# A change to a kernel

A Trainium2 kernel in raw Bass. Each change is traced through the code before it is run; then its result is given, and at the end why.

## The inputs

From the reference program:

~~~python
kernel_name = 'mk_perceiver_d1_seqx_r4_4cc269'
~~~

The reference program's inputs, by name, type and shape:

~~~text
x: float32 [8, 64, 512]
ctx_2048: float32 [8, 1601, 512]
L0_xattn_ln_w: float32 [512]
L0_xattn_ln_b: float32 [512]
L0_xattn_wq: float32 [2048, 512]
L0_xattn_wq_scale: float32 []
L0_xattn_q_in_scale: float32 [512]
L0_xattn_wqx: float32 [2048, 512]
L0_xattn_wqx_scale: float32 []
L0_xattn_qx_in_scale: float32 [512]
L0_xattn_wk: float32 [1024, 512]
L0_xattn_wk_scale: float32 []
L0_xattn_k_in_scale: float32 [512]
L0_xattn_wv: float32 [1024, 512]
L0_xattn_wv_scale: float32 []
L0_xattn_v_in_scale: float32 [512]
L0_xattn_w_kv_x: float32 [2048, 512]
L0_xattn_qln_w: float32 [128]
L0_xattn_qln_b: float32 [128]
L0_xattn_kln_w: float32 [128]
L0_xattn_kln_b: float32 [128]
L0_xattn_qxln_w: float32 [128]
L0_xattn_qxln_b: float32 [128]
L0_xattn_kxln_w: float32 [128]
L0_xattn_kxln_b: float32 [128]
L0_xattn_wproj: float32 [512, 4096]
L0_xattn_proj_w_scale: float32 []
L0_xattn_proj_in_scale: float32 []
L0_xattn_proj_smooth: float32 [4096]
L0_attn_w_qkv: float32 [512, 8192]
L0_attn_w_z: float32 [512, 4096]
L0_attn_w_b: float32 [512, 32]
L0_attn_w_a: float32 [512, 32]
L0_attn_conv_w: float32 [8192, 4]
L0_attn_dt_bias: float32 [32]
L0_attn_a_log: float32 [32]
L0_attn_norm_w: float32 [128]
L0_attn_w_out: float32 [4096, 512]
L0_ffn_gate_w: float32 [8, 512]
L0_ffn_w1: float32 [8, 1024, 512]
L0_ffn_w2: float32 [8, 512, 1024]
L0_ffn_w3: float32 [8, 1024, 512]
~~~

## The kernel

This version passes the check below. Parts that the changes do not touch are left out, as marked.

~~~python
import numpy as np
import concourse.bass as bass
from concourse import mybir
from contextlib import ExitStack
fp32 = mybir.dt.float32
f32r = mybir.dt.float32r
bf16 = mybir.dt.bfloat16
u16 = mybir.dt.uint16
ALU = mybir.AluOpType
ACT = mybir.ActivationFunctionType
AX = mybir.AxisListType
NB, SC, D = 8, 1601, 512
# ... lines 13 to 19 left out
KIND = (0, 0, 0, 0, 1, 1, 1, 1, 2, 2, 3, 3)
# ... lines 21 to 31 left out
class Again:
    def __init__(self, sem, base):
        self.sem, self.base = sem, base
    def at(self, n):
        return self.sem, self.base + n
def program(nc, x_in, vec_in, row_in, const_in, wattn_in, wk_in, wv_in, ctxt_in, ctxr_in, ctxn_in, wproj_in,
            wqkv_in, wz_in, wba_in, wout_in, gate_in, route_in, spare_in, moe_in, out):
    top = ExitStack()
    with top:
# ... lines 41 to 46 left out
        def dram(name, shape):
            return nc.dram_tensor(name, shape, fp32, kind="Internal").ap()
# ... lines 49 to 64 left out
        mv = lnw[:, 192:256].rearrange("p (i g k) -> p i g k", i=4, g=8)
        nv, rs, nmr = (lnw[:, 256 + 32 * k:288 + 32 * k].rearrange("p (i g) -> p i g", i=4) for k in range(3))
        half = sb("half", [128, 16])
# ... lines 68 to 78 left out
        vs, cs, ts = Steps(dv_step), Steps(ac_step), Steps(pe_step)
        d_x, d_vec, d_row, d_cst = sem("d_x"), sem("d_vec"), sem("d_row"), sem("d_cst")
        consts_set = sem("consts_set")
# ... lines 82 to 89 left out
        sb1 = stack_sb(s1)
        x0 = sb1("x0", [128, 4, 512])
        lnT = sb1("lnT", [128, 4, 512])
        yb1, eb1, mb1 = (sb1(n, [128, 4, 512], bf16) for n in ("yb", "eb", "mb"))
        tq1 = sb1("tq", [128, 4, 512])
        xq = sb1("xq", [128, 2, 4, 512], f32r)
        wraw, wh, wl = (z.rearrange("p (s c n) -> p s c n", s=2, c=4) for z in (wvf[:, :], whf[:, :], wlf[:, :]))
        qn = sb1("qn", [128, 2, 4, 512])
        qs = sb1("qs", [128, 8, NB, 2, 64])
        kk = sb1("kk", [128, 8, NB, 64])
        vv = sb1("vv", [128, 4, 8, 128])
        qxs = sb1("qxs", [128, 4, 512])
        bn1 = sb1("bn1", [128, 2, 16, 6])
        mv1 = sb1("mv1", [128, 2, 16, 2])
        nv1 = sb1("nv1", [128, 2, 16])
        rs1 = sb1("rs1", [128, 2, 16])
        nm1 = sb1("nm1", [128, 2, 16])
        pm = sb1("pm", [128, 2, 16, 64])
# ... lines 108 to 113 stand in the diff
        x_turned, lnT_done = sem("x_turned"), sem("lnT_done")
        quant_y, quant_x = sem("quant_y"), sem("quant_x")
        w_high, w_split = sem("w_high"), sem("w_split")
        proj = sem("proj")
        hn_var, hn_rs, hn_nm = sem("hn_var"), sem("hn_rs"), sem("hn_nm")
        hn_ac, hn_dv = sem("hn_ac"), sem("hn_dv")
        turned, heads_out, vv_out = sem("turned"), sem("heads_out"), sem("vv_out")
        def weight_load(sp, j):
            if j >= 2:
                sp.wait_ge(w_split, j - 1)
            sp.dma_start(wraw[:, j % 2, :, :], wattn_in[j]).then_inc(d_w[j % 2], 16)
        def s1_sp(sp):
# ... lines 126 to 128 left out
            sp.dma_start(cst[:, :, :], const_in).then_inc(d_cst, 16)
            for j in range(4):
                weight_load(sp, j)
            for j in range(12):
                if j + 4 < 12:
                    weight_load(sp, j + 4)
                if KIND[j] == 1:
                    for h in range(4):
                        hd, n = 4 * (j - 4) + h, 4 * (j - 4) + h
# ... lines 138 to 152 stand in the diff
        def quantize_first(dv, yb, eb, mb):
            t = vs(dv.tensor_scalar(yb[:, :, :], yb[:, :, :], 448.0, -448.0, ALU.min, ALU.max))
            dv.wait_ge(dv_step, t)
            t = vs(dv.tensor_scalar(eb[:, :, :].bitcast(u16), yb[:, :, :].bitcast(u16), 0x7F80, None, ALU.bitwise_and))
            dv.wait_ge(dv_step, t)
            return vs(dv.tensor_scalar(mb[:, :, :], eb[:, :, :], 2.0 ** -6, 1.5 * 2.0 ** 20, ALU.max, ALU.mult))
        def quantize_x_dv(dv, k, part, t):
            if part == 0:
                dv.wait_ge(quant_y, k + 1)
                return quantize_first(dv, yb1, eb1, mb1)
            if part == 1:
                dv.wait_ge(dv_step, t)
                return vs(dv.tensor_tensor(tq1[:, :, :], yb1[:, :, :], mb1[:, :, :], ALU.add))
            dv.wait_ge(dv_step, t)
            if k >= 2:
                dv.wait_ge(proj, 4 * (4 if k == 2 else 8))
            dv.tensor_tensor(xq[:, k % 2, :, :], tq1[:, :, :], mb1[:, :, :], ALU.subtract).then_inc(quant_x, 1)
            return t
# ... lines 171 to 180 stand in the diff
                dv.tensor_scalar(lnT[:, c, :], bank(c), vec[:, c:c + 1], vec[:, 4 + c:5 + c],
                                 ALU.mult, ALU.add).then_inc(lnT_done, 1)
            dv.reciprocal(rsc[:, 0:16], vec[:, 8:24]).then_inc(consts_set, 1)
            dv.reciprocal(rsc[:, 16:48], vec[:, 32:64]).then_inc(consts_set, 1)
            t = None
            for part in range(3):
                t = quantize_x_dv(dv, 0, part, t)
            dv.wait_ge(d_row, 16)
            for j in range(12):
                s, b0 = j % 2, 4 * (j % 2)
                wsc = row[:, 64 + KIND[j]:65 + KIND[j]]
                if KIND[j] < 3:
                    if j >= 2:
                        dv.wait_ge(hn_ac, j - 1)
                    for i in range(4):
                        dv.wait_ge(proj, 4 * j + i + 1)
                        for h in range(4):
                            tb = vs(dv.bn_stats(bn1[:, s, 4 * i + h, :], bank(b0 + i)[:, 128 * h:128 * h + 128]))
                    dv.wait_ge(dv_step, tb)
# ... lines 200 to 212 stand in the diff
                                            ALU.mult, ALU.mult).then_inc(hn_nm, 1)
                    if j >= 2:
                        dv.wait_ge(turned, 4 * (j - 2) + 4)
                    for i in range(2, 4):
                        for h in range(4):
                            m = 4 * i + h
# ... lines 219 to 260 stand in the diff
                        ac.wait_ge(turned, 4 * (j - 2) + 4)
                    for i in range(2):
                        for h in range(4):
                            m = 4 * i + h
# ... lines 265 to 270 stand in the diff
                        if kind == 0:
                            hd = 4 * j + h
                            dst = qs[:, hd // 2, :, hd % 2, :]
                        elif kind == 2:
                            dst = kk[:, 4 * (j - 8) + h, :, :]
                        else:
                            n = 4 * (j - 4) + h
                            dst = qxs[:, n % 4, :].rearrange("p (b s) -> p b s", b=NB)
                            if n >= 4:
                                ac.wait_ge(d_qx[n % 4], 16 * (n // 4))
# ... lines 281 to 286 stand in the diff
            po.tensor_tensor(wl[:, s, :, :], wraw[:, s, :, :], wh[:, s, :, :].bitcast(fp32),
# ... lines 288 to 313 stand in the diff
                    f = pe.matmul(bank(b0 + i), lhs, wl[:, s, c, :], start=False, stop=c == 3)
# ... lines 315 to 321 stand in the diff
                f.then_inc(x_turned, 1)
            project_pe(pe, 0)
            for j in range(12):
                if j + 1 < 12:
                    project_pe(pe, j + 1)
                if KIND[j] < 3:
                    s, b0 = j % 2, 4 * (j % 2)
                    pe.wait_ge(hn_ac, j + 1)
# ... lines 330 to 372 left out
        def s1b_sp(sp):
            sp.wait_ge(quant_x, 4)
# ... lines 375 to 391 left out
        def self_scores_pe(pe, i):
            if i == 0:
                pe.wait_ge(heads_out, 40)
                pe.wait_ge(vv_out, 8)
            else:
                pe.wait_ge(self_sub, i)
            for g in range(8):
                for b in range(2):
# ... lines 400 to 406 stand in the diff
                pe.wait_ge(self_co[0], i)
            for g in range(8):
# ... lines 409 to 414 stand in the diff
            for b in (1, 0):
                o = bank(4 + 2 * b, 2)
                for g in range(8):
                    f = pe.matmul(o[:, 128 * g:128 * g + 128], vv[64 * b:64 * b + 64, i, g, :],
                                  pT[64 * b:64 * b + 64, g, :], start=True, stop=True)
                f.then_inc(self_o, 1)
# ... lines 421 to 426 stand in the diff
        def self_max_dv(dv, i):
            s = i % 2
            am_ = am[:, s, :].rearrange("p (g b) -> p g b", g=8)
            dv.wait_ge(self_s, i + 1)
            t = vs(dv.tensor_reduce(am_, S, AX.X, ALU.max))
            dv.wait_ge(dv_step, t)
            if i >= 2:
                dv.wait_ge(self_turned, i - 1)
            dv.tensor_tensor(pm[:, s, :, :].rearrange("p (g b) t -> p g b t", g=8), S,
                             am_.unsqueeze(3).to_broadcast([128, 8, 2, 64]), ALU.subtract).then_inc(self_sub, 1)
        def self_sums_dv(dv, i):
            s = i % 2
            dv.wait_ge(self_exp, i + 1)
            t = vs(dv.tensor_reduce(asum[:, s, :], pm[:, s, :, :], AX.X, ALU.add))
            dv.wait_ge(dv_step, t)
            t = vs(dv.reciprocal(asum[:, s, :], asum[:, s, :]))
            dv.wait_ge(dv_step, t)
            dv.tensor_tensor(pm[:, s, :, :], pm[:, s, :, :], asum[:, s, :].unsqueeze(2).to_broadcast([128, 16, 64]),
                             ALU.mult).then_inc(self_p, 1)
# ... lines 446 to 450 left out
        def split_ctxt_ac(ac, n):
            w = TILES[n % 13][1]
            ac.wait_ge(d_ct[n % 3], 16 * (n // 3 + 1))
            if n >= 2:
                ac.wait_ge(kx_done, n - 1)
            ac.activation(cth[:, n % 2, :, 0:w], ctr[:, n % 3, :, 0:w], ACT.Copy).then_inc(ct_high, 1)
        def s1b_dv(dv):
            dv.wait_ge(proj, 48)
            self_max_dv(dv, 0)
            self_sums_dv(dv, 0)
# ... lines 461 to 474 stand in the diff
        def self_exp_ac(ac, i):
            ac.wait_ge(self_sub, i + 1)
            ac.activation(pm[:, i % 2, :, :], pm[:, i % 2, :, :], ACT.Exp, scale=SCALE).then_inc(self_exp, 1)
# ... lines 478 to 489 stand in the diff
                ac.activation(co[:, 0, :], bank(4, 2), ACT.Copy).then_inc(self_co[0], 1)
                if i == 0:
                    ac.wait_ge(d_wv, 16)
                ac.activation(wkh[:, i, :], wv[:, i, :], ACT.Copy).then_inc(wk_high, 1)
                if i == 2:
                    split_ctxt_ac(ac, 0)
                    split_ctxt_ac(ac, 1)
        kx_done, kx_var, kx_rs, kx_nm = sem("kx_done"), sem("kx_var"), sem("kx_rs"), sem("kx_nm")
# ... lines 498 to 699 left out
        def kx_stats_dv(dv, n):
# ... lines 701 to 707 left out
            for g in range(8):
                t = vs(dv.bn_aggr(mv[0:w, s, g, :], bns[0:w, s, g, :]))
            dv.wait_ge(dv_step, t)
            dv.tensor_scalar(nv[0:w, s, :], mv[0:w, s, :, 1], 1e-5, None, ALU.add).then_inc(kx_var, 1)
# ... lines 712 to 720 left out
        def kx_norm_dv(dv, n):
# ... lines 722 to 726 left out
            dv.scalar_tensor_tensor(nmr[0:w, s, :], mv[0:w, s, :, 0], -1.0, rs[0:w, s, :],
                                    ALU.mult, ALU.mult).then_inc(kx_nm, 1)
            kn_free(dv, n)
            for g in range(4, 8):
                f = dv.tensor_scalar(dst[0:w, g, :], src[:, 128 * g:128 * g + 128], mv[0:w, s, g, 0:1],
                                     rs[0:w, s, g:g + 1], ALU.subtract, ALU.mult)
# ... lines 733 to 739 left out
        def softmax_dv(dv, b, g):
# ... lines 741 to 744 left out
            dv.tensor_scalar(nb[:, s:s + 1], mx[:, s:s + 1], -SCALE, None, ALU.mult).then_inc(neg_max, 1)
        def rinv_dv(dv, b, g):
            s = g % 2
            dv.wait_ge(p_exp, 8 * b + g + 1)
            return vs(dv.reciprocal(rinv[:, s:s + 1], rsum[:, s:s + 1]))
# ... lines 750 to 758 left out
        def s3_dv(dv):
# ... lines 760 to 767 left out
            for b in range(NB):
# ... lines 769 to 787 left out
                dv.tensor_scalar(nb[:, 0:1], mx[:, 0:1], -SCALE, None, ALU.mult).then_inc(neg_max, 1)
                t_rinv = {0: rinv_dv(dv, b, 0)}
                split_ctxn_dv(dv, 13 * b + 12)
                for g in range(8):
# ... lines 792 to 808 left out
                    dv.tensor_scalar(pc[:, :], bank(6), rinv[:, g % 2:g % 2 + 1], None, ALU.mult).then_inc(pc_out, 1)
        def kx_norm_ac(ac, n):
# ... lines 811 to 816 left out
            for g in range(4):
                f = ac.activation(dst[0:w, g, :], src[:, 128 * g:128 * g + 128], ACT.Identity,
                                  scale=rs[0:w, s, g:g + 1], bias=nmr[0:w, s, g:g + 1])
            f.then_inc(kn_ac, 1)
        def k_out_ac(ac, n):
# ... lines 822 to 825 left out
            for p in range(2):
                ac.wait_ge(k_turned, 2 * n + p + 1)
                ac.activation(kf[:, 4 * p:4 * p + 4, o:o + w], bank(4 + p).rearrange("p (g t) -> p g t", g=4)[:, :, 0:w],
                              ACT.Identity, scale=vec[:, 30:31], bias=vec[:, 31:32]).then_inc(k_out, 1)
        def split_ctxn_ac(ac, n):
# ... lines 831 to 835 left out
            ac.activation(cnh[0:w, i, :], cnr[0:w, n % 2, :], ACT.Copy).then_inc(cn_high, 1)
        def p_exp_ac(ac, b, g):
# ... lines 838 to 845 left out
            ac.activation(pr[:, s, :], ps[:, 0:SC], ACT.Exp, scale=SCALE, bias=nb[:, s:s + 1],
                          accum_out=rsum[:, s:s + 1]).then_inc(p_exp, 1)
        def p_high_ac(ac, b, g, parts):
            m = 8 * b + g
            for w in parts:
# ... lines 851 to 856 left out
                ac.activation(pth[0:n, 4 * w:4 * w + q, :], src, ACT.Copy).then_inc(p_high, 1)
        def pcT_ac(ac, m):
# ... lines 859 to 861 left out
            ac.activation(pcT[:, :, :].rearrange("p c i -> p (c i)"), bank(7), ACT.Copy).then_inc(pcT_out, 1)
        def xo_ac(ac, m):
# ... lines 864 to 867 left out
            ac.activation(xo[:, s, :], bank(7)[:, 0:128], ACT.Copy).then_inc(xo_out, 1)
        def s3_ac(ac):
# ... lines 870 to 903 left out
                    p_high_ac(ac, b, g, (2, 3))
                    if g > 0:
                        pcT_ac(ac, m - 1)
                    if g == 7 and b + 1 < NB:
                        split_ctxt_ac(ac, 13 * b + 14)
                        split_ctxt_ac(ac, 13 * b + 15)
                    if g > 0:
                        xo_ac(ac, m - 1)
# ... lines 912 to 918 stand in the diff
                po.tensor_tensor(rs[0:w, s, :], nv[0:w, s, :], half[0:w, 0:8], ALU.pow).then_inc(kx_rs, 1)
        x = sb("x", [128, 4, 512])
        s3 = ExitStack()
        sb3 = stack_sb(s3)
        ca = sb3("ca", [128, 3, 4, 512])
        cq = sb3("cq", [128, 2, 4, 512], f32r)
        pw = sb3("pw", [128, 3, 4, 512])
        pwh = sb3("pwh", [128, 2, 4, 512], f32r)
# ... lines 927 to 948 left out
        def s4_ac(ac):
            for j in range(8):
# ... lines 951 to 953 left out
                for c in range(4):
                    f = ac.activation(yb3[:, c, :], ca[:, j % 3, c, :], ACT.Copy, scale=rsc[:, 16 + 4 * j + c:17 + 4 * j + c])
# ... lines 956 to 959 left out
                ac.activation(pwh[:, j % 2, :, :], pw[:, j % 3, :, :], ACT.Copy).then_inc(pw_high, 1)
# ... lines 961 to 983 left out
        def res_first_dv(dv, i, t):
# ... lines 985 to 987 left out
            t = vs(dv.bn_aggr(mv[:, i, 0, :], bns[:, i, 0, :]))
            dv.wait_ge(dv_step, t)
            dv.tensor_scalar(nv[:, i, 0:1], mv[:, i, 0, 1:2], 1e-5, None, ALU.add).then_inc(res_var, 1)
        def res_second_dv(dv, n, i, xn):
            dv.wait_ge(res_rs, 4 * n + i + 1)
            dv.tensor_scalar(xn[:, i, :], x[:, i, :], mv[:, i, 0, 0:1], rs[:, i, 0:1],
                             ALU.subtract, ALU.mult).then_inc(res_norm, 1)
        def res_po(po, n):
            for i in range(4):
                po.wait_ge(res_var, 4 * n + i + 1)
                po.tensor_tensor(rs[:, i, 0:1], nv[:, i, 0:1], half[:, 0:1], ALU.pow).then_inc(res_rs, 1)
# ... lines 999 to 1007 left out
        def halves_ac(ac, n, xh):
            for c in range(4):
                ac.wait_ge(res_turned, 4 * n + (4 if c == 0 else c + 1))
                ac.activation(xh[:, c, :], bank(c), ACT.Copy).then_inc(half_high, 1)
# ... lines 1012 to 1016 left out
        def s4_dv(dv):
            for j in range(8):
# ... lines 1019 to 1021 left out
                t = vs(dv.tensor_tensor(tq3[:, :, :], yb3[:, :, :], mb3[:, :, :], ALU.add))
# ... lines 1023 to 1026 left out
            t = vs(dv.tensor_tensor(psc[:, :], row[:, 68:69], row[:, 69:70], ALU.mult))
            dv.wait_ge(dv_step, t)
            dv.wait_ge(d_x, 32)
            for i in range(4):
                dv.wait_ge(attn_out, i + 1)
                t = vs(dv.scalar_tensor_tensor(x[:, i, :], bank(i), psc[:, 0:1], x[:, i, :], ALU.mult, ALU.add))
# ... lines 1033 to 1096 left out
        ba_turned, gate_exp, gate_add, gate_sp, g_sum = sem("ba_turned"), sem("gate_exp"), sem("gate_add"), sem("gate_sp"), sem("g_sum")
        g_done, ngc_out = sem("g_done"), sem("ngc_out")
        qkv_high, qkv_split, qkv_done = sem("qkv_high"), sem("qkv_split"), sem("qkv_done")
        tap0, conv_out, silu_out, cv_turned = sem("tap0"), sem("conv_out"), sem("silu_out"), sem("cv_turned")
        sq_out, sq_sum, vb_out = sem("sq_out"), sem("sq_sum"), sem("vb_out")
        rn_sqrt, rn_neg, norms_dv, g_turned, gT_out = sem("rn_sqrt"), sem("rn_neg"), sem("norms_dv"), sem("g_turned"), sem("gT_out")
        gz_split, gz_out = Again(self_o, 8), Again(self_pT, 4)
        d_gz = [Again(d_qx[2], 64), Again(d_qx[3], 64), Again(d_qb, 128)]
        d_qk, d_at = sems("d_qk", 4), sems("d_at", 4)
# ... lines 1106 to 1112 stand in the diff
        apC, apD, apA_out = Again(hn_nm, 10), Again(hn_ac, 10), Again(hn_dv, 10)
        apB_out, apC_out, apD_out = Again(turned, 40), Again(heads_out, 40), Again(vv_out, 8)
        rms_in, rms_out = Again(self_s, 4), Again(self_sub, 4)
        NPOS = 96
        def conv_of(s):
            return s if s < 32 else None if s % 2 == 0 else 32 + (s - 32) // 2
        def gate_of(s):
            return (s - 32) // 2 if s >= 32 and s % 2 == 0 else None
        def qkv_bank(s):
# ... lines 1122 to 1271 left out
        def core_load(sp, m):
# ... lines 1273 to 1275 left out
            elif m >= 2:
                former = 2 * m - 2 if m < 10 else 2 * m - 6
                sp.wait_ge(*at_out.at(former))
                sp.wait_ge(*kq_done.at(former))
# ... lines 1280 to 1284 left out
        def fetch(sp, n):
            sp.wait_ge(*d_z.at(16 * (n // 4 + 1)))
            sp.wait_ge(*zeroed.at(10))
# ... lines 1288 to 1292 left out
        def fetch_coupling(sp, n):
            sp.wait_ge(*zeroed.at(10))
# ... lines 1295 to 1354 left out
        def chunk_split_ac(ac, s):
# ... lines 1356 to 1358 left out
            ac.activation(wqh[:, s % 3, :, :], wr[:, s % 3, :, :], ACT.Copy).then_inc(qkv_high, 1)
        def s5_ac(ac):
            halves_ac(ac, 0, xh)
            ac.wait_ge(d_wba, 16)
            ac.activation(wbah[:, :, :], wba[:, :, :], ACT.Copy).then_inc(wba_high, 1)
            ac.wait_ge(ba_done, 1)
            ac.activation(baT[0:64, :], bank(4)[0:64, :], ACT.Copy).then_inc(baT_out, 1)
# ... lines 1366 to 1371 left out
            ac.activation(u2[:, :, :], u2[:, :, :], ACT.Ln, bias=1.0)
# ... lines 1373 to 1376 left out
            for step, i, k in stage_order():
# ... lines 1378 to 1388 left out
                elif step == "norm1":
                    ac.wait_ge(sq_sum, 32)
                    ac.activation(rn[:, :, :, :].rearrange("p i a k -> p a k i"),
                                  ssq[:, :, :].rearrange("p (a k) i -> p a k i", a=2),
                                  ACT.Sqrt, bias=eps6[:, 0:1]).then_inc(rn_sqrt, 1)
                elif step == "norm2":
                    ac.wait_ge(g_turned, 1)
                    ac.activation(gT[:, 0, :], bank(5)[:, 0:128], ACT.Copy, scale=-1.0)
                    ac.activation(gT[:, 1, :], bank(5)[:, 128:256], ACT.Copy).then_inc(gT_out, 1)
                elif step == "evict":
                    c = conv_of(i)
                    ac.wait_ge(qkv_done, i + 1)
                    if c is None:
# ... lines 1402 to 1404 left out
                        ac.activation(gz[:, t % 3, :], bank(qkv_bank(i)), ACT.Copy).then_inc(gz_out.sem, 1)
                    else:
# ... lines 1407 to 1411 left out
                        ac.activation(cv[:, cv_slot(c), :], bank(qkv_bank(i)), ACT.Copy, scale=cw[:, 4 * c + 3:4 * c + 4]).then_inc(tap0, 1)
                elif step == "build":
                    ac.wait_ge(*kq_done.at(n + 1))
# ... lines 1415 to 1418 left out
                    for a in range(2):
                        for b in range(2):
                            r = 64 * b
                            f = ac.activation(dst[r:r + 64, a, :, :], src[r:r + 64, a, :, r:r + 64], ACT.Copy,
                                              scale=rn[r:r + 64, n // 8, 1, 2 * (n % 8) + a:2 * (n % 8) + a + 1])
                    f.then_inc(kqs_out.sem, 1)
                elif step == "decay":
                    ac.wait_ge(*g_masked.at(n + 1))
                    for h in range(4):
                        g = gb_of(n)[:, h, 0, :]
                        f = ac.activation(g, g, ACT.Exp, bias=ngc[:, n // 8, 4 * (n % 8) + h:4 * (n % 8) + h + 1])
                    f.then_inc(decay.sem, 1)
                elif step == "p0":
# ... lines 1432 to 1434 left out
                    ac.activation(wa[:, n % 4, :], bank(3 + n % 5), ACT.Copy).then_inc(apA_out.sem, 1)
                elif step == "p2":
                    ac.wait_ge(*apC.at(n + 1))
                    ac.activation(wa[:, n % 4, :], bank(3 + n % 5), ACT.Copy).then_inc(apC_out.sem, 1)
# ... lines 1439 to 1459 left out
        def s5_po(po):
# ... lines 1461 to 1464 left out
            for step, i, k in stage_order():
                n = i
                if step == "split" and conv_of(i) is not None:
                    qkv_split_po(po, i)
                    if 4 <= i < 12:
                        po.memset(flat[(i - 4) // 4][:, 1024 * (i % 4):1024 * (i % 4) + 1024], 0.0).then_inc(zeroed.sem, 1)
                elif step == "start":
                    po.wait_ge(d_gt, 16)
                    po.memset(mt[:, :, :, :], 0.0).then_inc(zeroed.sem, 1)
                    po.memset(xt[:, :, :, :], 0.0).then_inc(zeroed.sem, 1)
                elif step == "back":
                    po.wait_ge(qkv_done, NPOS)
                    for q in range(4):
                        po.memset(flat[2][:, 1024 * q:1024 * q + 1024], 0.0).then_inc(zeroed.sem, 1)
                elif step == "build":
                    g, b = gb_of(n)[:, :, 0, :], gb_of(n)[:, :, 1, :]
                    po.wait_ge(*d_gb[n // 2 % 4].at(32 * (n // 8 + 1)))
                    po.tensor_tensor(g, g, negm.unsqueeze(1).to_broadcast([128, 4, 64]), ALU.add).then_inc(g_masked.sem, 1)
                    po.wait_ge(*kqs_out.at(n + 1))
                    po.tensor_tensor(pair(b), pair(b), kq_of(n, 0), ALU.mult).then_inc(b_scaled.sem, 1)
                elif step == "rms":
                    j, h = n // 4, 8 * (n % 4)
                    po.wait_ge(*rms_in.at(n + 1))
                    po.tensor_tensor(rms[:, j, h:h + 8], sso[:, j, h:h + 8], half[:, 0:8], ALU.pow).then_inc(rms_out.sem, 1)
# ... lines 1489 to 1492 left out
        def s5_pe(pe):
# ... lines 1494 to 1504 left out
            for step, i, k in stage_order():
# ... lines 1506 to 1537 left out
                elif step == "build":
                    pe.wait_ge(d_qk[n // 2 % 4], 16 * (n // 8 + 1))
                    if n >= 2:
                        pe.wait_ge(*kqs_out.at(n - 1))
# ... lines 1542 to 1544 left out
                    f.then_inc(kq_done.sem, 1)
                elif step == "back":
# ... lines 1547 to 1549 left out
                    pe.wait_ge(*kqs_out.at(16))
# ... lines 1551 to 1585 left out
        def s5_dv(dv):
# ... lines 1587 to 1591 left out
            t = vs(dv.tensor_scalar(u0[:, :, :], u0[:, :, :], 1.0, None, ALU.add))
            dv.wait_ge(dv_step, t)
            t_beta = vs(dv.reciprocal(beta[:, :, :], u0[:, :, :]))
            dv.tensor_tensor(u1[:, :, :], ba[:, :, 32:64], row[:, 0:32].unsqueeze(1).to_broadcast([128, 4, 32]),
                             ALU.add).then_inc(gate_add, 1)
            dv.wait_ge(gate_add, 1)
            dv.scalar_tensor_tensor(u2[:, :, :], u1[:, :, :], -1.0, u1[:, :, :], ALU.mult, ALU.max).then_inc(gate_add, 1)
            dv.wait_ge(gate_sp, 1)
            t = vs(dv.scalar_tensor_tensor(u1[:, :, :], u1[:, :, :], 0.0, u2[:, :, :], ALU.max, ALU.add))
            dv.wait_ge(dv_step, t)
            dv.scalar_tensor_tensor(gg[:, :, :], u1[:, :, :], -1.0, ea[:, :].unsqueeze(1).to_broadcast([128, 4, 32]),
                                    ALU.mult, ALU.mult).then_inc(g_sum, 1)
            dv.wait_ge(g_done, 1)
            dv.tensor_scalar(ngc[:, :, :].rearrange("p i h -> p (i h)"), bank(5)[:, 0:128], -1.0, None, ALU.mult).then_inc(ngc_out, 1)
            t = t_beta
            for step, i, k in stage_order():
# ... lines 1608 to 1610 left out
                elif step == "turn":
                    w = i % 2
                    if i < 32:
                        dv.wait_ge(sq_out, i + 1)
                        dv.tensor_reduce(ssq[:, i, :], sq[:, w, :].rearrange("p (i d) -> p i d", i=4), AX.X, ALU.add).then_inc(sq_sum, 1)
                    else:
                        dv.wait_ge(cv_turned, i + 1)
                        dv.tensor_tensor(vb[:, :, i - 32, :], bank(6 + w).rearrange("p (i d) -> p i d", i=4),
                                         beta[:, :, i - 32:i - 31].to_broadcast([128, 4, 128]), ALU.mult).then_inc(vb_out, 1)
                elif step == "norm1":
                    dv.wait_ge(dv_step, t_beta)
                    dv.wait_ge(rn_sqrt, 1)
                    t = vs(dv.reciprocal(rn[:, :, :, :], rn[:, :, :, :]))
                    dv.wait_ge(dv_step, t)
                    for q in range(4):
                        f = dv.scalar_tensor_tensor(
                            nbr[:, q, :].rearrange("p (k a) -> p k a", a=2), beta[:, q, :].rearrange("p (k a) -> p k a", a=2),
                            -1.0, rn[:, q, 1, :].unsqueeze(2).to_broadcast([128, 16, 2]), ALU.mult, ALU.mult)
                    f.then_inc(rn_neg, 1)
                    for q in range(4):
                        f = dv.tensor_scalar(
                            rq[:, q, :].rearrange("p (k a) -> p k a", a=2),
                            rn[:, q, 0, :].unsqueeze(2).to_broadcast([128, 16, 2]), float(128.0 ** -0.5), None, ALU.mult)
                    f.then_inc(norms_dv, 1)
                elif step == "evict" and conv_of(i) is not None:
# ... lines 1636 to 1639 left out
                    for j in (1, 2, 3):
                        f = dv.scalar_tensor_tensor(dst[:, :, j:64], src[:, :, 0:64 - j], cw[:, 4 * c + 3 - j:4 * c + 4 - j],
                                                    dst[:, :, j:64], ALU.mult, ALU.add)
# ... lines 1643 to 1645 left out
                elif step == "second":
# ... lines 1647 to 1649 left out
                    if j < 2:
                        dv.wait_ge(*zeroed.at(8))
                    elif j == 2:
                        dv.wait_ge(*zeroed.at(14))
                    else:
                        dv.wait_ge(*apD.at(n - 24 + 1))
                    for r in range(2):
                        f = dv.tensor_tensor(pair(aq[j][64 * r:64 * r + 64, h:h + 4, 64 * r:64 * r + 64]),
                                             pair(g[64 * r:64 * r + 64, :, :]), kq_of(n, 1, r), ALU.mult)
# ... lines 1659 to 1661 left out
                    dv.tensor_tensor(at_of(n), b, g, ALU.mult).then_inc(at_out.sem, 1)
                elif step == "solve":
# ... lines 1664 to 1673 left out
                    t = vs(dv.tensor_tensor(tv, am6[:, 0:k, k:k + 1].to_broadcast([128, k, w]),
                                            zz[:, k:k + 1, k:32].to_broadcast([128, k, w]), ALU.mult))
                    dv.wait_ge(dv_step, t)
                    f = dv.tensor_tensor(zz[:, 0:k, k:32], zz[:, 0:k, k:32], tv, ALU.add)
# ... lines 1678 to 1681 left out
                elif step == "p1":
                    dv.wait_ge(*apB.at(n + 1))
                    dv.tensor_tensor(wa[:, n % 4, :], bank(3 + n % 5), vb[:, n // 8, 4 * (n % 8):4 * (n % 8) + 4, :].rearrange("p h d -> p (h d)"),
                                     ALU.add).then_inc(apB_out.sem, 1)
                elif step == "p3":
                    j, h = n // 8, 4 * (n % 8)
                    dv.wait_ge(*apD.at(n + 1))
                    dv.tensor_tensor(vb[:, j, h:h + 4, :], bank(3 + n % 5).rearrange("p (h d) -> p h d", h=4),
                                     rq[:, j, h:h + 4].unsqueeze(2).to_broadcast([128, 4, 128]), ALU.mult).then_inc(apD_out.sem, 1)
                elif step == "rms":
                    j, h = n // 4, 8 * (n % 4)
                    dv.wait_ge(*sso_out.at(2 * n + 2))
                    dv.tensor_scalar(sso[:, j, h:h + 8], sso[:, j, h:h + 8], 1.0 / 128.0, 1e-6, ALU.mult, ALU.add).then_inc(rms_in.sem, 1)
# ... lines 1695 to 1717 left out
        d_or, d_gr = [Again(d_qx[0], 64), Again(d_pw[0], 48)], [Again(d_qx[1], 64), Again(d_ca[1], 48), Again(d_pw[1], 48)]
        o_high, o_low, gr_silu = Again(self_exp, 4), Again(self_p, 4), Again(self_turned, 4)
        og_out, og_turned, gated = Again(kx_var, 104), Again(kx_rs, 104), Again(kx_nm, 104)
        ot_high, ot_low, out_done = Again(kx_done, 104), Again(kn_ac, 104), Again(kn_dv, 104)
# ... lines 1722 to 1742 left out
        def split_o_ac(ac, j, h):
# ... lines 1744 to 1746 left out
            ac.activation(oh[j % 2][:, 2 * h:2 * h + 2, :], orw[j % 2][:, 2 * h:2 * h + 2, :], ACT.Copy).then_inc(o_high.sem, 1)
# ... lines 1748 to 1777 left out
        def og_ac(ac, n):
# ... lines 1779 to 1782 left out
            for h in range(4):
                f = ac.activation(og[:, n % 3, 128 * h:128 * h + 128], vb[:, i, 4 * j + h, :], ACT.Copy,
                                  scale=rms[:, i, 4 * j + h:4 * j + h + 1])
            f.then_inc(og_out.sem, 1)
        def s7_ac(ac):
            for n in range(32):
# ... lines 1789 to 1791 left out
                ac.activation(oth[:, n % 3, :], og2[:, n % 2, :], ACT.Copy).then_inc(ot_high.sem, 1)
# ... lines 1793 to 1799 left out
        def s7_dv(dv):
            for n in range(33):
                if n < 32:
# ... lines 1803 to 1807 left out
                    dv.scalar_tensor_tensor(og2[:, n % 2, :].rearrange("p (h t) -> p h t", h=4),
                                            bank(6 + n % 2).rearrange("p (h t) -> p h t", h=4), vec[:, 64:65],
                                            gr[j % 3][:, :, 128 * i:128 * i + 128], ALU.mult, ALU.mult).then_inc(gated.sem, 1)
# ... lines 1811 to 1818 left out
            for i in range(4):
                dv.wait_ge(*out_done.at(29 + i))
                t = vs(dv.tensor_tensor(x[:, i, :], bank(i), x[:, i, :], ALU.add))
# ... lines 1822 to 1862 left out
        before = sb8("before", [128, 4, 8])
# ... lines 1864 to 1875 left out
        gw_high, gw_low, lg_done = Again(pc_turned, 64), Again(pcT_out, 64), Again(xo_done, 64)
        lgT_out, lg_turned, lg_sub, lg_exp = Again(xo_out, 64), Again(cat_y, 8), Again(cat_q, 8), Again(pw_high, 8)
        sel_out, ranked, pos_out, eb_out = Again(pw_split, 8), Again(attn_out, 4), Again(pw_used, 7), Again(wba_high, 1)
        mo_high, mo_low, mine_out = Again(k_turned, 208), Again(k_out, 208), Again(scored, 128)
        up1_done, up3_done, down_done = Again(neg_max, 64), Again(p_exp, 64), Again(qkv_done, 96)
        h_silu, h_mul, h_turned = Again(p_turned, 256), Again(p_high, 256), Again(p_low, 256)
        h_high, h_low, y_out = Again(pv_done, 64), Again(pc_out, 64), Again(qkv_split, 64)
        xs_turned, xT_high, xT_low, row_kept = Again(tap0, 64), Again(conv_out, 64), Again(silu_out, 64), Again(cv_turned, 64)
        tagged, token_kept, wrow_out = Again(sq_out, 32), Again(sq_sum, 32), Again(vb_out, 32)
# ... lines 1885 to 1921 left out
        def row_keep_po(po, j):
            po.wait_ge(d_xs[j % 2], 16 * (j // 2 + 1))
            po.tensor_copy(token[:, j:j + 1], xs[:, j % 2, 520:521].bitcast(mybir.dt.int32)).then_inc(token_kept.sem, 1)
            po.tensor_tensor(wmul[:, j, :], xs[:, j % 2, 512:520], mine8[:, j, :], ALU.mult).then_inc(row_kept.sem, 1)
        def row_add(po, j):
# ... lines 1927 to 1932 left out
            po.indirect_dma_start(out, bass.IndirectOffsetOnAxis(ap=token[:, j:j + 1], axis=0), yo[:, j % 2, :], None,
                                  bounds_check=511, oob_is_err=False, compute_op=ALU.add).then_inc(d_acc, 16)
# ... lines 1935 to 2017 left out
        def chunk_high_ac(ac, q):
# ... lines 2019 to 2023 left out
            ac.activation(mh[:, q % 6, :], mr[:, q % RAW, :], ACT.Copy).then_inc(mo_high.sem, 1)
# ... lines 2025 to 2029 left out
        def h_high_ac(ac, u):
# ... lines 2031 to 2033 left out
            ac.activation(hh[:, u % 2, :, :].rearrange("p c t -> p (c t)"), bank(4 + u % 2), ACT.Copy).then_inc(h_high.sem, 1)
        def xT_high_ac(ac, j):
# ... lines 2036 to 2038 left out
            ac.activation(xTh[:, j % 2, :, :].rearrange("p c t -> p (c t)"), bank(7), ACT.Copy).then_inc(xT_high.sem, 1)
        def y_out_ac(ac, j):
# ... lines 2041 to 2044 left out
            ac.activation(yo[:, j % 2, :], bank(6), ACT.Copy, scale=wrow[:, j:j + 1]).then_inc(y_out.sem, 1)
        def s8_ac(ac):
            halves_ac(ac, 1, yh)
            ac.wait_ge(d_gw, 16)
            ac.activation(gwh[:, :, :], gw[:, :, :], ACT.Copy).then_inc(gw_high.sem, 1)
            ac.activation(warm[:, :], gw[:, 0, :], ACT.Exp)
            ac.wait_ge(*lg_done.at(1))
            ac.activation(lgT[0:8, :], bank(4)[0:8, :], ACT.Copy).then_inc(lgT_out.sem, 1)
# ... lines 2053 to 2078 left out
        def h_mul_dv(dv, u):
            dv.wait_ge(*h_silu.at(u + 1))
            dv.wait_ge(*up3_done.at(u + 1))
            dv.tensor_tensor(sl[:, u % 2, :], bank(2 * (u % 2) + 1), sl[:, u % 2, :], ALU.mult).then_inc(h_mul.sem, 1)
# ... lines 2083 to 2088 left out
        def route_dv(dv):
# ... lines 2090 to 2097 left out
            t = vs(dv.tensor_reduce(wsum[:, :], pb[:, :, :], AX.X, ALU.add))
            dv.wait_ge(dv_step, t)
            t = vs(dv.reciprocal(wsum[:, :], wsum[:, :]))
            dv.wait_ge(dv_step, t)
            t = vs(dv.tensor_tensor(pb[:, :, :], pb[:, :, :], over8(wsum[:, :]), ALU.mult))
# ... lines 2103 to 2109 left out
            for i in range(4):
                dv.wait_ge(dv_step, t_equal)
                t = vs(dv.tensor_tensor(cmp1[:, i, :, :], cmp1[:, i, :, :], later[:, :, :], ALU.mult))
            dv.wait_ge(dv_step, t)
            t = vs(dv.tensor_tensor(cmp0[:, :, :, :], cmp0[:, :, :, :], cmp1[:, :, :, :], ALU.add))
            dv.wait_ge(dv_step, t)
            t = vs(dv.tensor_reduce(cnt[:, :, :], cmp0[:, :, :, :], AX.X, ALU.add))
# ... lines 2117 to 2119 left out
            for i in range(4):
                dv.wait_ge(dv_step, t_none if i == 0 else t)
                nxt = before[:, i + 1, :] if i < 3 else total[:, :]
                f = dv.tensor_tensor(nxt, before[:, i, :], sel[:, i, :], ALU.add)
# ... lines 2124 to 2128 left out
            t = vs(dv.tensor_tensor(wf[:, :, :], pb[:, :, :], sel[:, :, :], ALU.mult))
            dv.wait_ge(dv_step, t)
            t = vs(dv.tensor_reduce(wsum[:, :], wf[:, :, :], AX.X, ALU.add))
            dv.wait_ge(dv_step, t)
            t = vs(dv.reciprocal(wsum[:, :], wsum[:, :]))
# ... lines 2134 to 2136 left out
            dv.tensor_tensor(xn8[:, :, 512:520], wf[:, :, :], over8(wsum[:, :]), ALU.mult).then_inc(tagged.sem, 1)
# ... lines 2138 to 2142 left out
            t = vs(dv.tensor_reduce(nblk[:, :], cmp0[:, 0, :, 0:4], AX.X, ALU.add))
            dv.wait_ge(dv_step, t)
            t = vs(dv.tensor_tensor(cmp1[:, 0, :, :], nblk[:, :].unsqueeze(1).to_broadcast([128, 8, 8]), later[:, :, :], ALU.mult))
            dv.wait_ge(dv_step, t)
            t = vs(dv.tensor_reduce(base[:, :], cmp1[:, 0, :, :], AX.X, ALU.add))
            dv.wait_ge(dv_step, t)
            t = vs(dv.scalar_tensor_tensor(slot[:, :, :], base[:, :].unsqueeze(1).to_broadcast([128, 4, 8]), 128.0, rank,
                                           ALU.mult, ALU.add))
            t_end = vs(dv.tensor_tensor(nblk[:, :], base[:, :], nblk[:, :], ALU.add))
            dv.wait_ge(dv_step, t)
            t = vs(dv.tensor_tensor(pick[:, :, :, :], slot[:, :, :].unsqueeze(2).to_broadcast([128, 4, 2, 8]),
                                    sel2[:, :, :, :], ALU.mult))
            dv.wait_ge(dv_step, t)
            t = vs(dv.tensor_reduce(posf[:, :, :], pick[:, :, :, :], AX.X, ALU.add))
# ... lines 2157 to 2162 left out
            t = vs(dv.tensor_reduce(ebf[:, :], cmpj[:, :, :], AX.X, ALU.add))
# ... lines 2164 to 2167 left out
        def row_weight_dv(dv, j):
            dv.wait_ge(*row_kept.at(j + 1))
            dv.tensor_reduce(wrow[:, j:j + 1], wmul[:, j, :], AX.X, ALU.add).then_inc(wrow_out.sem, 1)
# ... lines 2171 to 2282 left out
def kernel(**inputs):
# ... lines 2284 to 2288 left out
    for name in _ORDER:
        v = np.ascontiguousarray(laid[name])
        arrays["in_" + name] = v
        args.append(nc.dram_tensor("in_" + name, v.shape, mybir.dt.from_np(v.dtype), kind="ExternalInput").ap())
    args.append(nc.dram_tensor("out_0", (512, 512), fp32, kind="ExternalOutput").ap())
# ... lines 2294 to 2296 left out
~~~

## The check

Each version is built for the chip and then run in the instruction-level simulator with its race detector on. The run must end, and the outputs must be finite and agree with the reference within bounds. A version can fail by a data race, a semaphore race, a deadlock, NaN or inf, wrong values, a read of memory that it has not written, or a refusal by the build. The simulator fills memory that was never written with NaN and refuses most reads of bytes that still belong to an earlier tile.

## Change 1, to the kernel above

~~~diff
--- before.py
+++ after.py
@@ -108,6 +108,7 @@
         pT = sb1("pT", [128, 8, 128])
         am = sb1("am", [128, 2, 16])
         asum = sb1("asum", [128, 2, 16])
+        eps5 = sb1("eps5", [128, 1])
         s1.close()
         d_w, d_qx = sems("d_w", 2), sems("d_qx", 4)
         ln_var, ln_rs, ln_done = sem("ln_var"), sem("ln_rs"), sem("ln_done")
@@ -138,15 +139,15 @@
                         sp.wait_ge(heads_out, 4 * j + h + 1)
                         sp.dma_start(qx_d[:, :, hd // 2, hd % 2, :].rearrange("b p s -> p b s"),
                                      qxs[:, n % 4, :].rearrange("p (b s) -> p b s", b=NB)).then_inc(d_qx[n % 4], 16)
-        def layer_norm_dv(dv, n):
+        def layer_norm_dv(dv):
             for i in range(4):
                 t = vs(dv.bn_stats(bns[:, i, 0, :], x0[:, i, :]))
             for i in range(4):
                 dv.wait_ge(dv_step, t - 3 + i)
                 t2 = vs(dv.bn_aggr(mv[:, i, 0, :], bns[:, i, 0, :]))
             dv.wait_ge(dv_step, t2)
-            dv.tensor_scalar(nv[:, :, 0], mv[:, :, 0, 1], 1e-5, None, ALU.add).then_inc(ln_var, 1)
-            dv.wait_ge(ln_rs, n + 1)
+            dv.tensor_scalar(nv[:, :, 0], mv[:, :, 0, 1], 1.0 + 1e-5, 1e-10, ALU.mult, ALU.add).then_inc(ln_var, 1)
+            dv.wait_ge(ln_rs, 1)
             for i in range(4):
                 dv.tensor_scalar(x0[:, i, :], x0[:, i, :], mv[:, i, 0, 0:1], rs[:, i, 0:1],
                                  ALU.subtract, ALU.mult).then_inc(ln_done, 1)
@@ -171,10 +172,9 @@
         def s1_dv(dv):
             dv.memset(half[:, :], -0.5).then_inc(consts_set, 1)
             dv.memset(eps6[:, :], 1e-6).then_inc(consts_set, 1)
+            dv.memset(eps5[:, :], 1e-5).then_inc(consts_set, 1)
             dv.wait_ge(d_x, 16)
-            layer_norm_dv(dv, 0)
-            dv.wait_ge(ln_done, 4)
-            layer_norm_dv(dv, 1)
+            layer_norm_dv(dv)
             dv.wait_ge(d_vec, 16)
             for c in range(4):
                 dv.wait_ge(x_turned, c + 1)
@@ -200,13 +200,10 @@
                     for m in range(16):
                         tb = vs(dv.bn_aggr(mv1[:, s, m, :], bn1[:, s, m, :]))
                     dv.wait_ge(dv_step, tb)
-                    tb = vs(dv.tensor_scalar(nv1[:, s, :], mv1[:, s, :, 1], wsc, wsc, ALU.mult, ALU.mult))
+                    dv.tensor_scalar(nv1[:, s, :], mv1[:, s, :, 1], wsc, wsc, ALU.mult, ALU.mult).then_inc(hn_var, 1)
+                    dv.wait_ge(hn_rs, j + 1)
+                    tb = vs(dv.reciprocal(rs1[:, s, :], rs1[:, s, :]))
                     dv.wait_ge(dv_step, tb)
-                    dv.tensor_scalar(nv1[:, s, :], nv1[:, s, :], 1e-5, None, ALU.add).then_inc(hn_var, 1)
-                if j < 9:
-                    t = quantize_x_dv(dv, j // 3 + 1, j % 3, t)
-                if KIND[j] < 3:
-                    dv.wait_ge(hn_rs, j + 1)
                     tb = vs(dv.tensor_scalar(rs1[:, s, :], rs1[:, s, :], wsc, None, ALU.mult))
                     dv.wait_ge(dv_step, tb)
                     dv.scalar_tensor_tensor(nm1[:, s, :], mv1[:, s, :, 0], -1.0, rs1[:, s, :],
@@ -219,42 +216,51 @@
                             f = dv.tensor_scalar(qn[:, s, i, 128 * h:128 * h + 128], bank(b0 + i)[:, 128 * h:128 * h + 128],
                                                  mv1[:, s, m, 0:1], rs1[:, s, m:m + 1], ALU.subtract, ALU.mult)
                     f.then_inc(hn_dv, 1)
+                if j < 9:
+                    t = quantize_x_dv(dv, j // 3 + 1, j % 3, t)
         def quantize_x_ac(ac, k):
             if k >= 1:
                 ac.wait_ge(quant_x, k)
             for c in range(4):
                 f = ac.activation(yb1[:, c, :], lnT[:, c, :], ACT.Copy, scale=rsc[:, 4 * k + c:4 * k + c + 1])
             f.then_inc(quant_y, 1)
-        def split_weight_ac(ac, j):
+        def scale_weight_ac(ac, j):
             s, kind = j % 2, KIND[j]
             ac.wait_ge(d_w[s], 16 * (j // 2 + 1))
             for c in range(4):
                 t = cs(ac.activation(wraw[:, s, c, :], wraw[:, s, c, :], ACT.Copy,
                                      scale=vec[:, 8 + 4 * kind + c:9 + 4 * kind + c]))
+            return t
+        def split_weight_ac(ac, j, t):
             ac.wait_ge(ac_step, t)
             if j >= 2:
                 ac.wait_ge(proj, 4 * (j - 2) + 4)
-            ac.activation(wh[:, s, :, :], wraw[:, s, :, :], ACT.Copy).then_inc(w_high, 1)
+            ac.activation(wh[:, j % 2, :, :], wraw[:, j % 2, :, :], ACT.Copy).then_inc(w_high, 1)
         def s1_ac(ac):
             ac.wait_ge(d_vec, 16)
-            split_weight_ac(ac, 0)
+            t = scale_weight_ac(ac, 0)
+            split_weight_ac(ac, 0, t)
             ac.wait_ge(lnT_done, 4)
-            ac.wait_ge(consts_set, 4)
+            ac.wait_ge(consts_set, 5)
             quantize_x_ac(ac, 0)
-            split_weight_ac(ac, 1)
+            t = scale_weight_ac(ac, 1)
+            split_weight_ac(ac, 1, t)
+            t = scale_weight_ac(ac, 2)
+            split_weight_ac(ac, 2, t)
             ac.wait_ge(d_row, 16)
             for j in range(12):
                 s, kind, b0 = j % 2, KIND[j], 4 * (j % 2)
-                if j < 9 and j % 3 == 0:
-                    quantize_x_ac(ac, j // 3 + 1)
                 if j + 1 >= 10 and j + 1 < 12:
                     g0, b1 = 4 * (j + 1 - 10), 4 * ((j + 1) % 2)
                     for i in range(4):
                         ac.wait_ge(proj, 4 * (j + 1) + i + 1)
                         ac.activation(vv[:, i, g0:g0 + 4, :], bank(b1 + i).rearrange("p (g d) -> p g d", g=4), ACT.Copy,
                                       scale=row[:, 67:68]).then_inc(vv_out, 1)
-                if j + 2 < 12:
-                    split_weight_ac(ac, j + 2)
+                if kind < 3:
+                    ac.wait_ge(hn_var, j + 1)
+                    ac.activation(rs1[:, s, :], nv1[:, s, :], ACT.Sqrt, bias=eps5[:, 0:1]).then_inc(hn_rs, 1)
+                if j + 3 < 12:
+                    t = scale_weight_ac(ac, j + 3)
                 if kind < 3:
                     ac.wait_ge(hn_nm, j + 1)
                     if j >= 2:
@@ -265,6 +271,9 @@
                             f = ac.activation(qn[:, s, i, 128 * h:128 * h + 128], bank(b0 + i)[:, 128 * h:128 * h + 128],
                                               ACT.Identity, scale=rs1[:, s, m:m + 1], bias=nm1[:, s, m:m + 1])
                     f.then_inc(hn_ac, 1)
+                if j + 3 < 12:
+                    split_weight_ac(ac, j + 3, t)
+                if kind < 3:
                     wcol, bcol = ((24, 25), (28, 29), (26, 27))[kind]
                     for h in range(4):
                         src = bank(b0 + h).rearrange("p (b s) -> p b s", b=NB)
@@ -281,6 +290,8 @@
                         ac.wait_ge(turned, 4 * j + h + 1)
                         ac.activation(dst, src, ACT.Identity, scale=vec[:, wcol:wcol + 1],
                                       bias=vec[:, bcol:bcol + 1]).then_inc(heads_out, 1)
+                if j < 9 and j % 3 == 0:
+                    quantize_x_ac(ac, j // 3 + 1)
         def split_weight_po(po, j):
             s = j % 2
             po.wait_ge(w_high, j + 1)
@@ -288,26 +299,22 @@
                              ALU.subtract).then_inc(w_split, 1)
         def s1_po(po):
             po.wait_ge(consts_set, 1)
-            for n in range(2):
-                po.wait_ge(ln_var, n + 1)
-                po.tensor_tensor(rs[:, :, 0], nv[:, :, 0], half[:, 0:4], ALU.pow).then_inc(ln_rs, 1)
+            po.wait_ge(ln_var, 1)
+            po.tensor_tensor(rs[:, :, 0], nv[:, :, 0], half[:, 0:4], ALU.pow).then_inc(ln_rs, 1)
+            po.wait_ge(ln_done, 4)
             split_weight_po(po, 0)
-            split_weight_po(po, 1)
-            for j in range(12):
-                if KIND[j] < 3:
-                    po.wait_ge(hn_var, j + 1)
-                    po.tensor_tensor(rs1[:, j % 2, :], nv1[:, j % 2, :], half[:, 0:16], ALU.pow).then_inc(hn_rs, 1)
-                if j + 2 < 12:
-                    split_weight_po(po, j + 2)
+            po.wait_ge(quant_x, 1)
+            for j in range(1, 12):
+                split_weight_po(po, j)
         def project_pe(pe, j):
             s, kind, b0 = j % 2, KIND[j], 4 * (j % 2)
             pe.wait_ge(w_split, j + 1)
             pe.wait_ge(quant_x, kind + 1)
             if j < 2:
                 pe.wait_ge(lnT_done, 4)
-            else:
-                pe.wait_ge(heads_out, 4 * (j - 2) + 4)
             for i in range(4):
+                if j >= 2:
+                    pe.wait_ge(heads_out, 4 * (j - 2) + i + 1)
                 for c in range(4):
                     lhs = xq[:, kind % 2, c, 128 * i:128 * i + 128]
                     pe.matmul(bank(b0 + i), lhs, wh[:, s, c, :], start=c == 0, stop=False)
@@ -315,7 +322,7 @@
                 f.then_inc(proj, 1)
         def s1_pe(pe):
             pe.wait_ge(d_cst, 16)
-            pe.wait_ge(ln_done, 8)
+            pe.wait_ge(ln_done, 4)
             for c in range(4):
                 for i in range(4):
                     f = pe.transpose(bank(c)[:, 128 * i:128 * i + 128], x0[:, i, 128 * c:128 * c + 128], ident)
@@ -400,7 +407,7 @@
                     f = pe.matmul(S4[:, g, b, :], qs[:, g, 2 * i + b, :, :].rearrange("p h s -> p (h s)"),
                                   kk[:, g, 2 * i:2 * i + 2, :].rearrange("p b s -> p (b s)"), start=True, stop=True)
             f.then_inc(self_s, 1)
-        def self_values_pe(pe, i):
+        def self_turn_pe(pe, i):
             s = i % 2
             pe.wait_ge(self_p, i + 1)
             if i > 0:
@@ -409,6 +416,7 @@
                 f = pe.transpose(bank(4, 2)[:, 128 * g:128 * g + 128],
                                  pm[:, s, 2 * g:2 * g + 2, :].rearrange("p m t -> p (m t)"), ident)
             f.then_inc(self_turned, 1)
+        def self_values_pe(pe, i):
             pe.wait_ge(self_pT, i + 1)
             if i > 0:
                 pe.wait_ge(self_co[1], i)
@@ -421,6 +429,7 @@
         def s1b_pe(pe):
             self_scores_pe(pe, 0)
             for i in range(4):
+                self_turn_pe(pe, i)
                 if i + 1 < 4:
                     self_scores_pe(pe, i + 1)
                 self_values_pe(pe, i)
@@ -461,14 +470,13 @@
             for i in range(4):
                 if i + 1 < 4:
                     self_max_dv(dv, i + 1)
+                    self_sums_dv(dv, i + 1)
                 dv.wait_ge(self_o, 2 * i + 1)
                 if i > 0:
                     dv.wait_ge(d_co[1], 16 * i)
                 dv.tensor_copy(co[:, 1, :], bank(6, 2)).then_inc(self_co[1], 1)
                 dv.wait_ge(wk_high, i + 1)
                 dv.tensor_tensor(wkl[:, i, :], wv[:, i, :], wkh[:, i, :].bitcast(fp32), ALU.subtract).then_inc(wk_low, 1)
-                if i + 1 < 4:
-                    self_sums_dv(dv, i + 1)
                 if i == 2:
                     split_ctxt_dv(dv, 0)
                     split_ctxt_dv(dv, 1)
@@ -478,12 +486,12 @@
         def s1b_ac(ac):
             self_exp_ac(ac, 0)
             for i in range(4):
-                if i + 1 < 4:
-                    self_exp_ac(ac, i + 1)
                 ac.wait_ge(self_turned, i + 1)
                 if i > 0:
                     ac.wait_ge(self_o, 2 * i)
                 ac.activation(pT[:, :, :].rearrange("p g i -> p (g i)"), bank(4, 2), ACT.Copy).then_inc(self_pT, 1)
+                if i + 1 < 4:
+                    self_exp_ac(ac, i + 1)
                 ac.wait_ge(self_o, 2 * i + 2)
                 if i > 0:
                     ac.wait_ge(d_co[0], 16 * i)
@@ -912,7 +920,7 @@
             pcT_ac(ac, 63)
             xo_ac(ac, 63)
         def s3_po(po):
-            po.wait_ge(ln_done, 8)
+            po.wait_ge(ln_done, 4)
             for n in range(13 * NB):
                 w, s = TILES[n % 13][1], n % 13 % 4
                 po.wait_ge(kx_var, n + 1)
@@ -1106,7 +1114,7 @@
         d_gb = [Again(d_ct[0], 560), Again(d_ct[1], 560), Again(d_ct[2], 544), Again(d_cn[0], 832)]
         d_am, d_z, d_xt = Again(d_wv, 32), Again(d_ca[0], 48), [Again(d_co[0], 64), Again(d_co[1], 64), Again(d_ca[2], 32)]
         d_mt = [Again(d_pw[2], 32), Again(d_xo[0], 512)]
-        kq_done, kqs_out, zeroed = Again(ln_var, 2), Again(ln_rs, 2), Again(ln_done, 8)
+        kq_done, kqs_out, zeroed = Again(ln_var, 1), Again(ln_rs, 1), Again(ln_done, 4)
         g_masked, b_scaled, decay = Again(x_turned, 4), Again(lnT_done, 4), Again(quant_y, 4)
         aq_out, at_out, sso_out = Again(quant_x, 4), Again(w_high, 12), Again(w_split, 12)
         solved, apA, apB = Again(proj, 48), Again(hn_var, 10), Again(hn_rs, 10)
~~~

### Trace

1. The hunks, in order.
   - `eps5 = sb1("eps5", [128, 1])`, last in the s1 stack.
   - Layer norm runs once, with a new variance formula on `nv`; `ln_var`, `ln_rs` and `ln_done` now reach 1, 1 and 4.
   - A third memset makes `consts_set` reach 5.
   - Head norm: `rs1` comes from an ACT `Sqrt` with bias `eps5`, then a DVE `reciprocal`. `hn_rs` moves from Pool to ACT.
   - `quantize_x_dv` and `quantize_x_ac` move to the end of each j.
   - Weight scaling and splitting are separated and run three ahead.
   - Pool loses both `hn_rs` work and interleaving.
   - `project_pe` waits `heads_out` per bank.
   - PE waits `ln_done` 4.
   - Self attention: `self_turn_pe` is hoisted, `self_sums_dv` moves earlier, `self_exp_ac` moves after the pT copy.
   - `s3_po` waits 4; the `Again` bases are 1, 1 and 4.

2. Is one norm equal to two? With e = 1e-5, the two factors are (v+e)^-1/2 and (v/(v+e)+e)^-1/2. Their product is (v + e(v+e))^-1/2 = (v(1+e)+e²)^-1/2, and e² = 1e-10. The new line is exactly `1.0 + 1e-5, 1e-10, ALU.mult, ALU.add`. The second mean is zero. Values agree up to rounding.

3. Ordering in the norm: DVE waits `ln_rs` 1 from Pool, then makes four `ln_done` increments. PE reads `x0` after `ln_done` 4. Pool's later write of `rs` in `s3_po` also comes after 4, when DVE's reads of `rs` are complete. The removed DVE wait on `ln_done` guarded the second pass only.

4. `eps5` bytes: DVE writes them third, and ACT waits `consts_set` 5 before any `Sqrt`. The order is half, eps6, eps5, rsc, rsc, so 5 covers all of them; Pool's wait for 1 still means `half`. A [128,1] bias is the same operand form as `eps6`. Growth is 4 bytes and the total cannot be formed. It sits after `asum`, so no other s1 tile moves. Whether a later-stage tile overlaps it is in lines left out.

5. Head norm at j=0: DVE writes nv1 = v·w², `hn_var` 1. ACT writes rs1 = sqrt(nv1+1e-5), `hn_rs` 1. DVE waits it, reciprocates with a step wait, multiplies by wsc with a step wait, and writes nm1 with `hn_nm` 1. ACT then reads rs1 and nm1. The value is w/sqrt(v·w²+e), as before. The argument is positive; the Trainium skill (ScalarE page) gives measured sqrt error of 58 ULP, harmless here.

6. Slot reuse at j=2: does ACT overwrite rs1[0] while DVE still reads it for j=0? `hn_var` 3 comes from a DVE instruction behind those reads on a strict FIFO, after several step waits. ACT's own reads at j=0 are covered by `hn_ac` 1, which DVE waits for at j=2 before it makes `hn_var` 3. DVE rewrites nv1[0] after having waited `hn_rs` 1; nm1[0] is protected by `hn_ac` j-1 = 1. All ordered.

7. Weight pipeline start: ACT scales and splits 0, quantizes 0, then handles 1 and 2. Scale 2 waits `d_w[0]` 32; load 2 waits `w_split` 1, from Pool after `ln_done` 4. Split 2 waits `proj` 4: project 0 needs `w_split` 1 and `quant_x` 1, which DVE gives after `quant_y` 1. Pool's wait on `quant_x` 1 before split 1 depends only on these. No cycle.

8. Middle trip, j=3: ACT scales 6 (slot 0). Load 6 waits `w_split` 5, so Pool has read wraw and wh for weight 4. Split 6 waits `proj` 20, project 4. That needs `w_split` 5, `heads_out` 12 from ACT trip 2, and `quant_x` 2 from the end of DVE trip 2. PE issues project 4 before the transposes of 3. Nothing needs ACT's later work in trip 3.
   At m=11 (j=8) `proj` 40 is project 9, which is issued in PE trip 8. SP's load 11 comes at SP trip 7, after `heads_out` of trip 6 only. Good.

9. Could DVE stall on quantization? End of j=0 waits `quant_y` 2, made by ACT after heads 0. Those need `turned` 4, hence project 1 and both norm halves, all already issued. For k=2, part 0 at j=3 waits `quant_y` 3; ACT waits `quant_x` 2, from j=2. k=3 part 2 at j=8 waits `proj` 32, already passed. Project 10 needs `quant_x` 4 and `heads_out` 36; ACT waits for it at trip 9, after heads 8 and after DVE trip 8 can finish. Closed.

10. PSUM release: project j into `bank(b0 + i)` waits `heads_out` 4(j-2)+i+1. ACT's `src = bank(b0 + h)` is exactly that bank, evicted in h order. The other evictions read other banks, which collide only per bank × quadrant as the Trainium skill (PSUM page) states. For j=11 the last value is 40, the total from ten projections. Transposes of j-2 precede on PE. A start flag clears only its own bank.

11. Self attention, i=0: PE turns 0 into banks 4-5 after `self_p` 1, scores 1 after `self_sub` 1, then values 0 after `self_pT` 1. ACT copies pT at `self_turned` 1, then exp 1 at `self_sub` 2. DVE runs max 1 (`self_s` 2), sums 1 (`self_exp` 2), then waits `self_o` 1. No step needs a later one.
   At i=2: turn waits `self_co[0]` 2, from ACT trip 1; max 3 waits `self_turned` 2, when pm[1] is free; values wait `self_co[1]` 2, from DVE trip 1. At i=3 no exp or max remains; `self_o` reaches 8, matching `Again(self_o, 8)`.

12. pT: the ACT write waits `self_o` 2i, so values i-1 have read it. Banks 4-5 are copied to pT before values b=0 write them. The next turn waits the co copy. Banks 6-7 are guarded by `self_co[1]`.

13. Reused semaphores: `ln_var` 1, `ln_rs` 1, `ln_done` 4 match the new bases, so `kqs_out`, `kq_done` and `zeroed` keep their relative counts. `hn_var` and `hn_rs` still end at 10. Only ACT can satisfy stage-1 `hn_rs` waits. Any absolute wait on these in left-out lines is not visible.

14. No printed fault was found. The riskiest new access is ACT's in-place-shared rs1 write, closed by `ac.wait_ge(hn_var, j + 1)`, followed by DVE's `dv.wait_ge(hn_rs, j + 1)`. The forecast is a pass, with residual risk in the unseen lines.

Verdict before the run: it passes the check (chance of passing: 85 in 100).

### Result

The version passed the check.

## Why change 1 passed

A near version deadlocked:

~~~text
DeadlockException: Deadlock detected!
simulate(): machine quiescent with 22 timeline(s) still parked — deadlock:
  core 0 I-10299: parked on SemWait { wait: SyncWait { sync_type: semaphore, id: 165, ant_name: Some("kx_nm"), wait_mode: sem_ge_imm, wait_value: Some(1), wait_reg: None }, receive_overhead_ns: 8 }
  core 0 I-15571: parked on SemWait { wait: SyncWait { sync_type: semaphore, id: 120, ant_name: Some("ln_done"), wait_mode: sem_ge_imm, wait_value: Some(8), wait_reg: None }, receive_overhead_ns: 8 }
[cut]
~~~

From that version to this one:

~~~diff
--- before.py
+++ after.py
@@ -921,5 +921,5 @@
             xo_ac(ac, 63)
         def s3_po(po):
-            po.wait_ge(ln_done, 8)
+            po.wait_ge(ln_done, 4)
             for n in range(13 * NB):
                 w, s = TILES[n % 13][1], n % 13 % 4
~~~

The change halves the layer norm. `layer_norm_dv(dv)` is now called once, and its four `.then_inc(ln_done, 1)` leave `ln_done` at 4, where the two passes left 8. Every absolute wait on that semaphore had to follow, including the one far away at the head of `s3_po`: `po.wait_ge(ln_done, 4)`.

The near version differs only in that line, with 8, and its message shows a wait on `ln_done` for 8 still parked. The later increments of the same semaphore cannot fill the gap: `zeroed = Again(ln_done, 4)` is incremented by Pool in `s5_po`, behind the blocked `s3_po`.

Held there, Pool never issues the `ALU.pow` that increments `kx_rs`. DVE's `nmr` line, which increments `kx_nm`, reads `rs`. That likely explains the other printed wait, `kx_nm` for 1; DVE's own wait on `kx_rs` is in left-out lines.

With 4, Pool proceeds once all four normalisations, the last readers of the layer-norm `rs`, have completed. In the kernel before the change 8 was right, because two passes made eight increments. The deciding rule is a count: a `wait_ge` passes only if enough increments are reachable without it. It follows from the code, and the message confirms the parked wait.

The trace in hindsight. The forecast was right. Step 3 decided it: it counts four `ln_done` increments and sets Pool's write of `rs` in `s3_po` after 4. Step 13 matches the `Again` bases to the new totals 1, 1 and 4. Step 14 names the `rs1` write as riskiest, while the near version broke at the `s3_po` wait, which the trace covers only briefly and without following what 8 would do. Step 4 left later overlap of `eps5` to unseen lines, and step 13 left other absolute waits there; the pass settles both for the simulator only. A run on a chip: not run.

To carry over. When a change removes passes that increment a semaphore, recount its total and check every absolute wait on it, in later stages too, together with the bases of names that reuse it; an increment queued behind the wait on the same engine cannot satisfy it.
